# A change to a kernel

A Trainium2 kernel in raw Bass. Each change is traced through the code before it is run; then its result is given, and at the end why.

## The inputs

From the reference program:

~~~python
kernel_name = 'mk_seq_postln_d2_jaxref_r8_02b5e2'
~~~

The reference program's inputs, by name, type and shape:

~~~text
L0_attn_x: float32 [4, 256, 256]
L0_attn_wq: float32 [256, 256]
L0_attn_wk: float32 [256, 256]
L0_attn_wv: float32 [256, 256]
L0_attn_wo: float32 [256, 256]
L0_attn_fq1_w: float32 [16, 16]
L0_attn_fq1_b: float32 [16]
L0_attn_fq2_w: float32 [16, 16]
L0_attn_fq2_b: float32 [16]
L0_attn_fk1_w: float32 [16, 16]
L0_attn_fk1_b: float32 [16]
L0_attn_fk2_w: float32 [16, 16]
L0_attn_fk2_b: float32 [16]
L0_attn_norm_w: float32 [16]
L0_ffn_W_gate: float32 [16, 256]
L0_ffn_W_qkv: float32 [768, 256]
L1_attn_qkv_w: float32 [6144, 256]
L1_attn_out_w: float32 [256, 2048]
L1_attn_gate_w: float32 [2048, 256]
L1_attn_norm_w: float32 [2048]
L1_ffn_norm1_w: float32 [256]
L1_ffn_norm2_w: float32 [256]
L1_ffn_wq: float32 [256, 2048]
L1_ffn_wk: float32 [256, 512]
L1_ffn_wv: float32 [256, 512]
L1_ffn_wo: float32 [2048, 256]
L1_ffn_gate_w: float32 [256, 8]
L1_ffn_w1: float32 [8, 256, 512]
L1_ffn_w3: float32 [8, 256, 512]
L1_ffn_w2: float32 [8, 512, 256]
~~~

## The kernel

This version passes the check below. Parts that the changes do not touch are left out, as marked.

~~~python
from contextlib import ExitStack
import numpy as np
import concourse.bass as bass
from concourse import mybir
F32 = mybir.dt.float32
F32R = mybir.dt.float32r
BF16 = mybir.dt.bfloat16
ALU = mybir.AluOpType
ACT = mybir.ActivationFunctionType
X = mybir.AxisListType.X
P = 128
LEAD = 8
EPS = 1e-5
BATCH, SEQ, D = 4, 256, 256
TOK = BATCH * SEQ
NT = TOK // P
KD = D // P
TPB = SEQ // P
CAUSAL = 384
H0, HD0 = 16, 16
H1, HD1 = 32, 64
PAIRS = H1 // 2
HQ, HKV, HDQ = 16, 4, 128
GROUP = HQ // HKV
EXPERTS, FF = 8, 512
# ... lines 26 to 31 left out
class Core:
    def __init__(self, nc, dram, out, ctx):
        self.nc, self.dram, self.out, self.ctx = nc, dram, out, ctx
        self.ps = ctx.enter_context(nc.psum_tensor("ps", [P, 8, 512], F32))
# ... lines 36 to 39 left out
        self.ident = self.consts[:, C_IDENT:C_IDENT + P]
        self.tri = self.consts[:, C_TRI:C_TRI + CAUSAL]
        self.parity = self.consts[:, C_PAR:C_PAR + 2]
        self.iota = self.consts[:, C_IOTA:C_IOTA + 16]
        self.ident16 = self.tile(ctx, "ident16", [P, P], BF16)
        self.neg16 = self.tile(ctx, "neg16", [P, CAUSAL], BF16)
# ... lines 46 to 48 left out
        self.scratch = self.tile(ctx, "scratch", [P, NT, D])
# ... lines 50 to 55 left out
    def tile(self, ctx, name, shape, dt=F32):
        return ctx.enter_context(self.nc.sbuf_tensor(name, shape, dt))
    def sems(self, ctx, prefix, names):
        return [self.ctx.enter_context(self.nc.semaphore(f"{prefix}_{n}")) for n in names.split()]
    def cleared_sems(self, names):
        return [self.spent.pop(0) for _ in names.split()]
def give_lead(eng, sems):
    for s in sems:
        eng.sem_inc(s, LEAD)
def need(eng, sem, value):
    if value > 0:
        eng.wait_ge(sem, value)
class Chain:
    def __init__(self, eng, sem, base=0):
        self.eng, self.sem, self.base, self.n = eng, sem, base, 0
    def __call__(self, ins):
        self.n += 1
        ins.then_inc(self.sem, 1)
        self.eng.wait_ge(self.sem, self.base + self.n)
# ... lines 75 to 82 left out
def keep_warm(c, pe, out, n):
    for _ in range(n):
        pe.matmul(out, c.warm16[:, 0:P], c.warm16[:, 0:out.shape[1]], start=True, stop=True)
def layer0_linear_attention(c):
    nc, ps = c.nc, c.ps
    QUADS = 4
    KEPT = 5
    ROWS = 32
    with ExitStack() as ctx:
        def sb(name, shape, dt=F32):
            return c.tile(ctx, "a_" + name, shape, dt)
# ... lines 94 to 99 left out
        q_all = sb("q_all", [P, KD, TOK])
# ... lines 101 to 106 left out
        o_sb = sb("o_sb", [P, 2, 512])
# ... lines 108 to 113 left out
        pe_sems = p_ps, map_ps, s_ps, pv_ps, o_turned, on_turned, wo_ps = c.sems(ctx, "a", "p_ps map_ps s_ps pv_ps o_turned on_turned wo_ps")
        dve_sems = x_split, w_hi, w_split, made16, f_ready, sm_ready, sum_ready, var_ready, r_ready, on_ready, y_ready, bias_ready = c.sems(
            ctx, "a", "x_split w_hi w_split made16 f_ready sm_ready sum_ready var_ready r_ready on_ready y_ready bias_ready")
        act_sems = x_hi, p_ready, second_ready, o_ready, sq_ready, sd_ready, oT_ready = c.sems(
# ... lines 118 to 133 left out
        def _(sp):
# ... lines 135 to 146 left out
        def _(pool):
# ... lines 148 to 153 left out
        def _(dve):
# ... lines 155 to 169 left out
            def masks(b, quad):
                n = QUADS * b + quad
                dve.wait_ge(s_ps, n + 1)
                need(dve, pv_ps, n - KEPT + 1)
                for two in range(2):
                    dve.tensor_tensor(s_m[:, n % KEPT, 2 * two:2 * two + 2, :], ps[:, 2 + 2 * two:4 + 2 * two, 0:CAUSAL],
                                      c.tri.unsqueeze(1).broadcast_to((P, 2, CAUSAL)), ALU.mult).then_inc(sm_ready, 1)
# ... lines 177 to 190 left out
            def add(b):
# ... lines 192 to 225 left out
        def _(act):
# ... lines 227 to 230 left out
            def projected(n):
                kind, half, m = order[n]
                act.wait_ge(p_ps, n + 1)
                if kind == V:
                    dst = v_all[:, 4 * half + 2 * m:4 * half + 2 * m + 2, :].rearrange("p t d -> p (t d)")
                else:
                    dst = (q_all, k_all)[kind][:, m, half * 512:(half + 1) * 512]
# ... lines 238 to 287 left out
        def _(pe):
            def project(n):
# ... lines 290 to 299 left out
                else:
                    cols, tok = slice(m * P, (m + 1) * P), slice(half * 512, (half + 1) * 512)
# ... lines 302 to 312 left out
            def scores(b, quad):
                par, m = quad // 2, quad % 2
                n = QUADS * b + quad
                tok, late = slice(b * SEQ, (b + 1) * SEQ), slice(b * SEQ + P, (b + 1) * SEQ)
                if n == 0:
                    pe.wait_ge(f_ready, seconds(len(mapped)))
                need(pe, sm_ready, 2 * n)
                groups = [(ps[:, 2 + g, :], slice(ROWS * g, ROWS * (g + 1))) for g in range(4)]
                for bank, rows in groups:
                    pe.matmul(bank[:, 0:SEQ], k_map[rows, m, b * SEQ:b * SEQ + P], q_par[rows, par, m, tok], start=True, stop=True)
                for bank, rows in groups:
                    mm = pe.matmul(bank[:, SEQ:CAUSAL], k_map[rows, m, late], q_par[rows, par, m, late], start=True, stop=True)
                mm.then_inc(s_ps, 1)
            def values(b, quad):
                par, m = quad // 2, quad % 2
                n = QUADS * b + quad
                pe.wait_ge(p_ready, 9 + b)
                if quad == 0:
                    need(pe, on_ready, TPB * b)
                if quad == 2:
                    need(pe, oT_ready, b)
                pe.wait_ge(sm_ready, 2 * n + 2)
                out = ps[:, 6 + quad // 2, quad % 2 * SEQ:(quad % 2 + 1) * SEQ]
                heads = [(out[ROWS * g:ROWS * g + HD0, :], slice((8 * m + 2 * g + par) * HD0, (8 * m + 2 * g + par + 1) * HD0)) for g in range(4)]
                for g, (o, h) in enumerate(heads):
                    pe.matmul(o, v_all[:, TPB * b, h], s_m[:, n % KEPT, g, 0:SEQ], start=True, stop=False)
                for g, (o, h) in enumerate(heads):
                    mm = pe.matmul(o[:, P:SEQ], v_all[:, TPB * b + 1, h], s_m[:, n % KEPT, g, SEQ:CAUSAL], start=False, stop=True)
                mm.then_inc(pv_ps, 1)
            def turn(b):
                pe.wait_ge(o_ready, 2 * b + 2)
                for t in range(TPB):
                    for j in range(QUADS):
                        mm = pe.transpose(ps[:, 6 + t, j * P:(j + 1) * P], o_sb[:, j // 2, j % 2 * SEQ + t * P:j % 2 * SEQ + (t + 1) * P], c.ident)
                    mm.then_inc(o_turned, 1)
            def turn_back(b):
                pe.wait_ge(on_ready, TPB * (b + 1))
# ... lines 350 to 373 left out
            pe.wait_ge(p_ready, 12)
# ... lines 375 to 399 left out
def normalise(c, tag, src, dst, rms=False, turned=None, weight=None, store=False, following=None, rms_too=None):
    nc, ps = c.nc, c.ps
    with ExitStack() as ctx:
        def sb(name, shape, dt=F32):
            return c.tile(ctx, f"{tag}_{name}", shape, dt)
# ... lines 405 to 414 left out
        if not c.norm_sems:
            c.norm_sems = c.sems(ctx, "norm", names)
# ... lines 417 to 420 left out
        def _(pool):
# ... lines 422 to 424 left out
        def _(sp):
# ... lines 426 to 429 left out
            if store:
                for t in range(NT):
                    sp.wait_ge(n_ready, so["n_ready"] + t + 1)
                    sp.dma_start(c.out[:, t, :], dst[:, t, :]).then_inc(stored, 16)
                sp.wait_ge(stored, so["stored"] + 16 * NT)
        @block.vector
        def _(dve):
            if rms:
                dve.wait_ge(stat_done, so["stat_done"] + NT)
                dve.tensor_scalar(var[:], sd[:], 1.0 / D, EPS, ALU.mult, ALU.add).then_inc(var_ready, 1)
            else:
# ... lines 441 to 446 left out
                dve.tensor_scalar(var[:], mv[:, :, 1], EPS, None, ALU.add).then_inc(var_ready, 1)
            dve.wait_ge(sd_ready, so["sd_ready"] + 1)
            dve.reciprocal(rstd[:], sd[:]).then_inc(rstd_ready, 1)
            dve.wait_ge(rstd_ready, so["rstd_ready"] + 1)
            if rms_too is not None:
# ... lines 452 to 456 left out
                dve.tensor_scalar(rstd2[:], var[:], EPS, None, ALU.add).then_inc(var_ready, 1)
                dve.wait_ge(sd_ready, so["sd_ready"] + 2)
                dve.reciprocal(rstd2[:], sd[:]).then_inc(rstd_ready, 1)
# ... lines 460 to 464 left out
            for t in range(NT if rms_too is None else 0):
                if rms:
                    dve.tensor_scalar(dst[:, t, :], src[:, t, :], rstd[:, t:t + 1], None, ALU.mult).then_inc(n_ready, 1)
                else:
                    dve.tensor_scalar(dst[:, t, :], src[:, t, :], mv[:, t, 0:1], rstd[:, t:t + 1], ALU.subtract, ALU.mult).then_inc(n_ready, 1)
            if turned in ("split", "both"):
                for n in range(4):
                    half, k = n // 2, n % 2
                    dve.wait_ge(hi_ready, so["hi_ready"] + n + 1)
                    cols = slice(half * 512, (half + 1) * 512)
                    if weight is None:
                        dve.tensor_tensor(c.xTl[:, k, cols], ps[:, n, :], c.xTh[:, k, cols].bitcast(F32), ALU.subtract).then_inc(lo_ready, 1)
                    else:
                        dve.scalar_tensor_tensor(c.xTl[:, k, cols], ps[:, n, :], wcol[:, k:k + 1], c.xTh[:, k, cols].bitcast(F32),
                                                 ALU.mult, ALU.subtract).then_inc(lo_ready, 1)
        @block.scalar
        def _(act):
# ... lines 482 to 488 left out
            if rms_too is not None:
                act.wait_ge(var_ready, so["var_ready"] + 2)
                act.activation(sd[:], rstd2[:], ACT.Sqrt).then_inc(sd_ready, 1)
                for t in range(NT):
                    act.activation(dst[:, t, :], src[:, t, :], ACT.Identity, scale=rstd[:, t:t + 1], bias=shift[:, t:t + 1])
            if weight is not None:
                act.wait_ge(w_in, so["w_in"] + 16)
            for n in range(4 if turned else 0):
                half, k = n // 2, n % 2
                act.wait_ge(turn_ps, so["turn_ps"] + n + 1)
                if turned == "both":
                    act.activation(c.xT[:, k, half * 512:(half + 1) * 512], ps[:, n, :], ACT.Copy)
                to = (c.xT if turned == "whole" else c.xTh)[:, k, half * 512:(half + 1) * 512]
                if weight is None:
                    act.activation(to, ps[:, n, :], ACT.Copy).then_inc(hi_ready, 1)
                else:
                    act.activation(to, ps[:, n, :], ACT.Copy, scale=wcol[:, k:k + 1]).then_inc(hi_ready, 1)
        @block.tensor
        def _(pe):
            if turned:
                keep_warm(c, pe, ps[:, 7, :], 20)
            for n in range(4 if turned else 0):
                half, k = n // 2, n % 2
                pe.wait_ge(n_ready, so["n_ready"] + 4 * half + 4)
                for t in range(4):
                    mm = pe.transpose(ps[:, n, t * P:(t + 1) * P], (dst if rms_too is None else rms_too)[:, 4 * half + t, k * P:(k + 1) * P], c.ident)
                mm.then_inc(turn_ps, 1)
            if turned:
                keep_warm(c, pe, ps[:, 7, :], 10)
        raised = {"stat_done": NT, "mean_done": 0 if rms else NT, "var_ready": 2 if rms_too is not None else 1,
                  "sd_ready": 2 if rms_too is not None else 1, "rstd_ready": 5 if rms_too is not None else 1,
                  "n_ready": NT,
                  "w_in": 16 if weight is not None else 0, "turn_ps": 4 if turned else 0, "hi_ready": 4 if turned else 0,
                  "lo_ready": 4 if turned in ("split", "both") else 0, "stored": 16 * NT if store else 0}
        c.norm_counts = {n: so[n] + raised[n] for n in raised}
# ... lines 524 to 533 stand in the diff
        wh, wl = c.wh_gated, c.wl_gated
# ... lines 535 to 562 stand in the diff
                sp.sem_clear(sem)
# ... lines 564 to 589 stand in the diff
            dve.tensor_tensor(top, emax, erec, ALU.mult)
            link(dve.tensor_tensor(eq, e, wide(emax), ALU.is_equal))
            link(dve.scalar_tensor_tensor(cand, eq, -16.0, c.iota.unsqueeze(1).broadcast_to((P, NT, H0)), ALU.mult, ALU.add))
# ... lines 593 to 761 stand in the diff
        def sb(name, shape, dt=F32):
            return c.tile(ctx, "d_" + name, shape, dt)
        self.c = c
        self.stage = sb("stage", [P, self.PROJ + D + 1])
        self.wh = sb("wh", [P, KD, 3 * P], F32R)
        self.wl = sb("wl", [P, KD, 3 * P], F32R)
        self.stage_v = sb("stage_v", [P, KD, 2, P])
        self.wvh = sb("wvh", [P, KD, 2, P], F32R)
        self.wvl = sb("wvl", [P, KD, 2, P], F32R)
        self.wo = sb("wo", [P, D])
        self.wo_hi = sb("wo_hi", [P, D], F32R)
        self.wo_lo = sb("wo_lo", [P, D], F32R)
        self.nought = sb("nought", [P, 1])
        self.qk_in, self.g_in, self.v_in, self.o_in, self.zeroed = c.sems(ctx, "d", "qk_in g_in v_in o_in zeroed")
        self.qk_high, self.qk_split, self.g_high, self.g_split, self.v_high, self.v_split, self.o_scaled, self.o_high, self.o_split = c.sems(
            ctx, "d", "qk_high qk_split g_high g_split v_high v_split o_scaled o_high o_split")
    def projections(self, tile, cols):
        return tile.rearrange("p (k n) -> p k n", k=KD)[:, :, cols]
    def load_qk(self, sp, n):
        cols = slice(0, 2 * P)
        source = self.projections(self.c.dram["w_decay"][n % PAIRS][:, 0:self.PROJ], cols)
        sp.dma_start(self.projections(self.stage[:, 0:self.PROJ], cols), source).then_inc(self.qk_in, 16)
    def load_g(self, sp, n):
        cols = slice(2 * P, 3 * P)
        source = self.projections(self.c.dram["w_decay"][n % PAIRS][:, 0:self.PROJ], cols)
        sp.dma_start(self.projections(self.stage[:, 0:self.PROJ], cols), source).then_inc(self.g_in, 16)
    def load_v(self, sp, n):
        for j in range(2):
            source = self.projections(self.c.dram["w_decay"][(2 * n + j) % PAIRS][:, 0:self.PROJ], slice(3 * P, 4 * P))
            sp.dma_start(self.stage_v[:, :, j, :], source).then_inc(self.v_in, 16)
    def load_o(self, sp, n):
        sp.dma_start(self.stage[:, self.PROJ:], self.c.dram["w_decay"][n % PAIRS][:, self.PROJ:]).then_inc(self.o_in, 16)
    def split_qk(self, pool, n):
# ... lines 795 to 797 left out
        pool.tensor_tensor(wh, qk, self.nought[:].unsqueeze(1).broadcast_to((P, KD, 2 * P)), ALU.add).then_inc(self.qk_high, 1)
        pool.wait_ge(self.qk_high, n + 1)
        pool.tensor_tensor(wl, qk, wh.bitcast(F32), ALU.subtract).then_inc(self.qk_split, 1)
    def split_g(self, pool, n):
# ... lines 802 to 804 left out
        pool.tensor_tensor(wh, g, self.nought[:].unsqueeze(1).broadcast_to((P, KD, P)), ALU.add).then_inc(self.g_high, 1)
        pool.wait_ge(self.g_high, n + 1)
        pool.tensor_tensor(wl, g, wh.bitcast(F32), ALU.subtract).then_inc(self.g_split, 1)
    def split_v(self, pool, n):
        stage, wh, wl = (t[:].rearrange("p k j n -> p (k j n)") for t in (self.stage_v, self.wvh, self.wvl))
        pool.wait_ge(self.v_in, 32 * (n + 1))
        pool.tensor_tensor(wh, stage, self.nought[:].broadcast_to((P, KD * 2 * P)), ALU.add).then_inc(self.v_high, 1)
        pool.wait_ge(self.v_high, n + 1)
        pool.tensor_tensor(wl, stage, wh.bitcast(F32), ALU.subtract).then_inc(self.v_split, 1)
    def split_o(self, pool, n):
        wo, norm_w = self.stage[:, self.PROJ:self.PROJ + D], self.stage[:, self.PROJ + D:].broadcast_to((P, D))
        pool.wait_ge(self.o_in, 16 * (n + 1))
        pool.tensor_tensor(self.wo[:], wo, norm_w, ALU.mult).then_inc(self.o_scaled, 1)
        pool.wait_ge(self.o_scaled, n + 1)
        pool.tensor_tensor(self.wo_hi[:], self.wo[:], self.nought[:].broadcast_to((P, D)), ALU.add).then_inc(self.o_high, 1)
        pool.wait_ge(self.o_high, n + 1)
        pool.tensor_tensor(self.wo_lo[:], self.wo[:], self.wo_hi[:].bitcast(F32), ALU.subtract).then_inc(self.o_split, 1)
    def high_o(self, act, n):
        act.wait_ge(self.o_in, 16 * (n + 1))
        act.activation(self.wo_hi[:], self.stage[:, self.PROJ:self.PROJ + D], ACT.Copy, scale=self.stage[:, self.PROJ + D:]).then_inc(self.o_high, 1)
# ... lines 825 to 840 left out
def layer1_decay_attention(c, pre, following):
    nc, ps = c.nc, c.ps
    HALF = TOK // 2
    STEPS = 2 * PAIRS
    with ExitStack() as ctx:
        def sb(name, shape, dt=F32):
            return c.tile(ctx, "d_" + name, shape, dt)
# ... lines 848 to 850 left out
        decay = sb("decay", [P, 2, CAUSAL])
        q_T = sb("q_T", [P, HALF])
# ... lines 853 to 855 left out
        s_m = sb("s_m", [P, 2, 4, CAUSAL])
        sq = sb("sq", [P, HALF])
        sq_sum = sb("sq_sum", [P, TOK])
# ... lines 859 to 864 left out
        (decay_in,) = c.sems(ctx, "d", "decay_in")
        qk_ps, v_ps, g_ps, s_ps, pv_ps, op_ps, ss_ps = c.sems(ctx, "d", "qk_ps v_ps g_ps s_ps pv_ps op_ps ss_ps")
        sm_ready, og_ready, out_lo, qk_lo, var_ready, rs_ready = c.sems(ctx, "d", "sm_ready og_ready out_lo qk_lo var_ready rs_ready")
        qk_out, v_out, g_out, out_hi, qk_hi, sq_ready, acc_out, sd_ready = c.sems(ctx, "d", "qk_out v_out g_out out_hi qk_hi sq_ready acc_out sd_ready")
        sq_added, zeros = c.sems(ctx, "d", "sq_added zeros")
# ... lines 870 to 872 left out
        def _(sp):
# ... lines 874 to 878 left out
            for s in range(STEPS):
                if s + 2 < STEPS:
# ... lines 881 to 895 left out
        def _(pool):
# ... lines 897 to 901 left out
            for s in range(STEPS + 1):
# ... lines 903 to 911 left out
                if s >= 1:
                    cols = slice((s - 1) // PAIRS * HALF, ((s - 1) // PAIRS + 1) * HALF)
                    pool.wait_ge(sq_ready, s)
                    pool.tensor_tensor(sq_sum[:, cols], sq_sum[:, cols], sq[:], ALU.add).then_inc(sq_added, 1)
        @block.vector
        def _(dve):
            def low_queries(s):
                dve.wait_ge(qk_hi, 2 * s + 1)
                dve.tensor_tensor(q_lo, q_T[:], q_hi.bitcast(F32), ALU.subtract).then_inc(qk_lo, 1)
# ... lines 921 to 923 left out
            def mask(s, b):
                dve.wait_ge(s_ps, 2 * s + b + 1)
# ... lines 926 to 928 left out
                dve.tensor_tensor(s_m[:, s % 2, 2 * b:2 * b + 2, :], ps[:, 2 + 2 * b:4 + 2 * b, 0:CAUSAL], decay[:], ALU.mult).then_inc(sm_ready, 1)
            def gate_out(s):
                dve.wait_ge(pv_ps, s + 1)
                dve.wait_ge(g_out, s + 1)
                need(dve, out_hi, s)
                dve.scalar_tensor_tensor(gated[:], gate[:, s % 2, :], 1.0, ps[:, VALUES_OF, :], ALU.add, ALU.mult).then_inc(og_ready, 1)
# ... lines 935 to 938 left out
            def variance(half):
                cols = slice(4 * half, 4 * half + 4)
                dve.wait_ge(ss_ps, half + 1)
                dve.tensor_scalar(stat[:, 0, cols], ps[:, 3, 0:4], 1.0 / (H1 * HD1), EPS, ALU.mult, ALU.add).then_inc(var_ready, 1)
            def scale(half):
                cols = slice(4 * half, 4 * half + 4)
# ... lines 945 to 979 left out
        def _(act):
# ... lines 981 to 990 left out
            def root(half):
                cols = slice(4 * half, 4 * half + 4)
# ... lines 993 to 1032 left out
        def _(pe):
# ... lines 1034 to 1047 left out
            def values_in(j):
# ... lines 1049 to 1053 left out
                for t in (2 * b, 2 * b + 1):
                    cols = slice(first + t * P, first + (t + 1) * P)
# ... lines 1056 to 1062 left out
            def scores(s):
                pe.wait_ge(qk_lo, 2 * s + 2)
                pe.wait_ge(v_out, s + 1)
                for b in range(2):
                    heads = [(ps[:, 2 + 2 * b + h, :], slice(h * HD1, (h + 1) * HD1)) for h in range(2)]
                    queries, late = slice(b * SEQ, (b + 1) * SEQ), slice(b * SEQ + P, (b + 1) * SEQ)
                    for n, (k, q) in enumerate(((k_hi, q_lo), (k_lo, q_hi), (k_hi, q_hi))):
                        for bank, rows in heads:
                            pe.matmul(bank[:, 0:SEQ], k[rows, b, :], q[rows, queries], start=(n == 0), stop=(n == 2))
                    for bank, rows in heads:
                        mm = pe.matmul(bank[:, SEQ:CAUSAL], k_T[rows, late], q_T[rows, late], start=True, stop=True)
                    mm.then_inc(s_ps, 1)
            def values(s):
                need(pe, sq_ready, s)
                pe.wait_ge(v_out, 2 * (s // 2) + 2)
                for b in range(2):
                    pe.wait_ge(sm_ready, 2 * s + b + 1)
                    outs = [ps[r:r + HD1, VALUES_OF, b * SEQ:(b + 1) * SEQ] for r in (0, HD1)]
                    for n, out in enumerate(outs):
                        pe.matmul(out, v[:, s // 2 % 2, TPB * b, s % 2, n * HD1:(n + 1) * HD1], s_m[:, s % 2, 2 * b + n, 0:SEQ], start=True, stop=False)
                    for n, out in enumerate(outs):
                        mm = pe.matmul(out[:, P:SEQ], v[:, s // 2 % 2, TPB * b + 1, s % 2, n * HD1:(n + 1) * HD1], s_m[:, s % 2, 2 * b + n, SEQ:CAUSAL], start=False, stop=True)
                mm.then_inc(pv_ps, 1)
# ... lines 1086 to 1124 left out
        def sb(name, shape, dt=F32):
            return c.tile(ctx, "e_" + name, shape, dt)
# ... lines 1127 to 1149 left out
def layer1_grouped_attention(c, pre, spent):
    nc, ps = c.nc, c.ps
    PIECES = 1 + GROUP
    with ExitStack() as ctx:
        def sb(name, shape, dt=F32):
            return c.tile(ctx, "e_" + name, shape, dt)
# ... lines 1156 to 1162 left out
        q_T = sb("q_T", [P, 2, TOK])
        by_cos = sb("by_cos", [P, 2, 512])
        by_sin = sb("by_sin", [P, 2, 512])
        neg_max = sb("neg_max", [P, 4, 2])
        sums = sb("sums", [P, 4, 2])
        rsum = sb("rsum", [P, 4, 2])
        probs = sb("probs", [P, 4, CAUSAL])
        probsT = sb("probsT", [P, 2, CAUSAL])
        o_hi = sb("o_hi", [P, 2, SEQ], F32R)
        o_lo = sb("o_lo", [P, 2, SEQ], F32R)
        table = sb("table", [P, 1])
        stage_in, wo_in = c.sems(ctx, "e", "stage_in wo_in")
        pe_sems = proj_ps, v_ps, s_ps, t_ps, pv_ps, wo_ps = c.sems(ctx, "e", "proj_ps v_ps s_ps t_ps pv_ps wo_ps")
        dve_sems = w_hi, w_split, turned_ps, nm_ready, rs_ready, v_copied, pT_ready, wo_high, wo_split, o_low = c.sems(
            ctx, "e", "w_hi w_split turned_ps nm_ready rs_ready v_copied pT_ready wo_high wo_split o_low")
        act_sems = v_ready, p_ready, o_high = c.sems(ctx, "e", "v_ready p_ready o_high")
        pool_sems = roped, pn_ready = c.sems(ctx, "e", "roped pn_ready")
        block = ctx.enter_context(nc.Block())
        ITEMS = GROUP * BATCH
# ... lines 1182 to 1187 left out
        at = {key: n for n, key in enumerate(ring)}
# ... lines 1189 to 1206 left out
        def _(sp):
# ... lines 1208 to 1215 left out
        def _(pool):
            give_lead(pool, pool_sems)
            def rotate(key, count, slot):
                pool.wait_ge(turned_ps, count)
                dst = k_T[:, half_of(key)] if key[0] == "k" else q_T[:, key[1] // 2 % 2, half_of(key)]
# ... lines 1221 to 1236 left out
        def _(dve):
# ... lines 1238 to 1400 left out
TILE = 256
TILES = (2 * TOK + EXPERTS * (TILE - 1)) // TILE
SLOTS = TILES * TILE
# ... lines 1404 to 1406 left out
        def sb(name, shape, dt=F32):
            return c.tile(ctx, "f_" + name, shape, dt)
        self.c = c
        self.rows = c.nc.dram_tensor("slot_rows", (SLOTS, D), F32).ap()
# ... lines 1411 to 1430 left out
def layer1_experts(c, pre):
    nc, ps = c.nc, c.ps
    W1, W3, W2, WC = pre.W1, pre.W3, pre.W2, pre.WC
    FT = FF // P
    PARTS = (slice(W1, W3), slice(W3, W2), slice(W2, WC))
    GATHERS = 4
    with ExitStack() as ctx:
        def sb(name, shape, dt=F32):
            return c.tile(ctx, "f_" + name, shape, dt)
# ... lines 1440 to 1445 left out
        earlier = sb("earlier", [P, EXPERTS + 1, EXPERTS])
# ... lines 1447 to 1450 left out
        picked = sb("picked", [P, 2, NT, EXPERTS])
# ... lines 1452 to 1456 left out
        table = sb("table", [P, 1])
# ... lines 1458 to 1460 left out
        rows = sb("rows", [P, TILES, 2, D])
# ... lines 1462 to 1476 left out
        z_ps, lg_ps, rank_ps, t_ps, a_ps, b_ps, y_ps = c.cleared_sems("z_ps lg_ps rank_ps t_ps a_ps b_ps y_ps")
        chain, hot_ready, slots_ready, expert_ready, d_ready, p_ready, w_split, x_low, h_ready, lo_ready, y_out, var_ready, rstd_ready, n_ready = c.cleared_sems(
            "chain hot_ready slots_ready expert_ready d_ready p_ready w_split x_low h_ready lo_ready y_out var_ready rstd_ready n_ready")
        z_copied, ex_ready, w_high, x_high, silu_ready, hi_ready, sd_ready = c.cleared_sems("z_copied ex_ready w_high x_high silu_ready hi_ready sd_ready")
# ... lines 1481 to 1705 left out
            def turn(j):
                rows_landed(pe, j)
                need(pe, x_low, KD * (j - 1))
                for k in range(KD):
                    for h in range(2):
                        at = k * TILE + h * P
                        mm = pe.transpose(ps[:, 6 + j % 2, at:at + P], rows[:, j, h, k * P:(k + 1) * P], c.ident)
                mm.then_inc(t_ps, 1)
# ... lines 1714 to 1762 left out
    ident = np.eye(P)
# ... lines 1764 to 1768 left out
    par = np.stack([(np.arange(P) // HD0 % 2 == n) * float(HD0) ** -0.5 for n in range(2)], axis=1)
    iota = np.tile(np.arange(16.0), (P, 1))
# ... lines 1771 to 1838 left out
~~~

## The check

Each version is built for the chip and then run in the instruction-level simulator with its race detector on. The run must end, and the outputs must be finite and agree with the reference within bounds. A version can fail by a data race, a semaphore race, a deadlock, NaN or inf, wrong values, a read of memory that it has not written, or a refusal by the build. The simulator fills memory that was never written with NaN and refuses most reads of bytes that still belong to an earlier tile. The race detector takes semaphore waits and drains, with what follows from them, as order. Queue order serves between TensorE's matmuls and transposes, except in the row-tile case below; on another engine it does not order a compute instruction's write after an earlier compute instruction's read, whatever the distance. It also counts as data races, when nothing orders them, two engines on one PSUM bank and 32-partition quadrant, reads included; two matmuls from different row tiles of one tiling mode into one bank and quadrant; and two Pool instructions in which different Q7 cores both read or both write the same 16 partitions, the cores being counted from each operand's start partition. A wait on an engine's compute instruction covers its earlier compute instructions. Most reads of SBUF or PSUM bytes last written under another tensor's name are refused, padding included.

## Change 1, to the kernel above

~~~diff
--- before.py
+++ after.py
@@ -524,10 +524,12 @@
 def layer0_gated_attention(c, following):
     nc, ps = c.nc, c.ps
     QKV = 3 * D
-    SLOTS = 2
-    ITEMS = SLOTS * H0
-    QUADS = ITEMS // 4
-    PAD = 32
+    ROWS = PAD = 32
+    SPREAD = P + HD0
+    PER = H0 // 2
+    STEPS = BATCH * PER
+    QUADS = STEPS // 2
+    KEPT, KEPT_T = 3, 4
     with ExitStack() as ctx:
         def sb(name, shape, dt=F32):
             return c.tile(ctx, "g_" + name, shape, dt)
@@ -535,28 +537,32 @@
         z_T = sb("z_T", [H0, TOK])
         gate = sb("gate", [P, 6, NT, H0])
         gstat = sb("gstat", [P, 6, NT])
-        picked = sb("picked", [P, 2, H0, HD0])
-        k_tok = sb("k_tok", [P, NT, HD0])
-        v_pad = sb("v_pad", [P, NT, PAD])
-        k_pad = c.scratch[:].rearrange("p t (a n) -> p t a n", a=2)
-        k_rows = sb("k_rows", [P, 8, TOK])
+        picked = sb("picked", [P, 2, 2, H0, HD0])
+        kv_tok = sb("kv_tok", [P, NT, 2, PAD])
+        k_pad = sb("k_pad", [P, NT, 2 * SPREAD])
+        k_par = sb("k_par", [P, 2, TOK])
         q_all = c.xT
-        q_T = sb("q_T", [P, SLOTS, KD, SEQ])
-        v_seq = sb("v_seq", [P, SLOTS, TPB, PAD])
-        neg_max = sb("neg_max", [P, 4, 2])
-        probs = sb("probs", [P, 4, CAUSAL])
-        probsT = sb("probsT", [P, 8, CAUSAL])
+        neg_max = sb("neg_max", [P, 4, 2, 2])
+        probs = sb("probs", [P, KEPT, 2, CAUSAL])
+        probsT = sb("probsT", [P, KEPT_T, 2, CAUSAL])
         o_sb = sb("o_sb", [P, 2, 512])
         o_tok = sb("o_tok", [P, 2, H0, HD0])
         rsum = sb("rsum", [P, 2, H0])
-        table = sb("table", [P, 1])
-        pool_sems = (padded,) = c.sems(ctx, "g", "padded")
-        pe_sems = z_ps, lg_ps, kv_ps, q_ps, kT_ps, s_ps, t_ps, pv_ps, o_turned = c.sems(
+        (padded,) = c.sems(ctx, "g", "padded")
+        z_ps, lg_ps, kv_ps, q_ps, kT_ps, s_ps, t_ps, pv_ps, o_turned = c.sems(
             ctx, "g", "z_ps lg_ps kv_ps q_ps kT_ps s_ps t_ps pv_ps o_turned")
-        dve_sems = z_ready, picked_ps, k_ready, copied, nm_ready, pT_ready, rs_ready, o_scaled, kT_copied, chain = c.sems(
-            ctx, "g", "z_ready picked_ps k_ready copied nm_ready pT_ready rs_ready o_scaled kT_copied chain")
-        act_sems = z_copied, e_ready, q_ready, kT_ready, p_ready, o_ready = c.sems(ctx, "g", "z_copied e_ready q_ready kT_ready p_ready o_ready")
+        z_ready, picked_ps, kv_ready, nm_ready, pT_ready, rs_ready, o_scaled, chain = c.sems(
+            ctx, "g", "z_ready picked_ps kv_ready nm_ready pT_ready rs_ready o_scaled chain")
+        z_copied, e_ready, q_ready, k_ready, kT_ready, p_ready, o_ready = c.sems(
+            ctx, "g", "z_copied e_ready q_ready k_ready kT_ready p_ready o_ready")
         block = ctx.enter_context(nc.Block())
+        def banks(n):
+            return 2 * (n % 2)
+        def heads(n):
+            quad, par = n % PER // 2, n % 2
+            return [(4 * quad + par, par, 2 * (quad % 2), quad // 2), (4 * quad + par + 2, par, 2 * (quad % 2) + 1, quad // 2)]
+        def out_bank(b, t):
+            return ps[:, 0 if b == BATCH - 1 and t == 1 else 7, :]
         @block.sync
         def _(sp):
             for sem in c.spent:
@@ -564,26 +570,23 @@
             following.load(sp)
         @block.gpsimd
         def _(pool):
-            give_lead(pool, pool_sems)
-            pool.memset(c.scratch[:], 0.0).then_inc(padded, 1)
-            pool.memset(v_pad[:], 0.0).then_inc(padded, 1)
-            pool.wait_ge(padded, LEAD + 2)
-            pool.memset(v_pad[:, :, HD0:HD0 + 1], 1.0).then_inc(padded, 1)
-            pool.memset(k_rows[:], 0.0).then_inc(padded, 1)
+            pool.memset(kv_tok[:], 0.0).then_inc(padded, 1)
+            pool.memset(k_pad[:], 0.0).then_inc(padded, 1)
+            pool.wait_ge(padded, 1)
+            pool.memset(kv_tok[:, :, 1, HD0:HD0 + 1], 1.0).then_inc(padded, 1)
             following.prepare(pool)
         @block.vector
         def _(dve):
-            give_lead(dve, dve_sems)
-            link = Chain(dve, chain, LEAD)
+            link = Chain(dve, chain)
             z, e, cand, one_hot, top_hot, eq = (gate[:, n] for n in range(6))
             nmax, esum, emax, erec, top, first = (gstat[:, n] for n in range(6))
             def wide(a):
                 return a.unsqueeze(2).broadcast_to((P, NT, H0))
-            dve.wait_ge(lg_ps, LEAD + 1)
+            dve.wait_ge(lg_ps, 1)
             logits = ps[:, 0, 0:NT * H0].rearrange("p (t h) -> p t h", t=NT)
             link(dve.tensor_reduce(nmax, logits, X, ALU.max, negate=True))
             dve.tensor_tensor(z, logits, wide(nmax), ALU.add).then_inc(z_ready, 1)
-            dve.wait_ge(e_ready, LEAD + 1)
+            dve.wait_ge(e_ready, 1)
             dve.tensor_reduce(esum, e, X, ALU.add)
             link(dve.tensor_reduce(emax, e, X, ALU.max))
             link(dve.reciprocal(erec, esum))
@@ -593,169 +596,182 @@
             link(dve.tensor_reduce(first, cand, X, ALU.min))
             link(dve.tensor_tensor(one_hot, cand, wide(first), ALU.is_equal))
             link(dve.tensor_tensor(top_hot, one_hot, wide(top), ALU.mult))
-            dve.wait_ge(padded, LEAD + 3)
+            dve.wait_ge(padded, 3)
+            def pick(t):
+                dve.wait_ge(kv_ps, t + 1)
+                kv = ps[:, 5 + t % 3, :].rearrange("p (a h d) -> p a h d", a=2, h=H0)
+                for a, hot in enumerate((one_hot, top_hot)):
+                    mul = dve.tensor_tensor(picked[:, t % 2, a], kv[:, a], hot[:, t, :].unsqueeze(2).broadcast_to((P, H0, HD0)), ALU.mult)
+                mul.then_inc(picked_ps, 1)
+            def gather(t):
+                dve.wait_ge(picked_ps, t + 1)
+                dve.tensor_reduce(kv_tok[:, t, :, 0:HD0], picked[:, t % 2].rearrange("p a h d -> p a d h"), X, ALU.add).then_inc(kv_ready, 1)
+            def maxima(n):
+                dve.wait_ge(s_ps, n + 1)
+                need(dve, p_ready, n - 3)
+                pair = ps[:, banks(n):banks(n) + 2, :]
+                dve.tensor_reduce(neg_max[:, n % 4, 0], pair[:, :, 0:P], X, ALU.max, negate=True)
+                dve.tensor_reduce(neg_max[:, n % 4, 1], pair[:, :, P:CAUSAL], X, ALU.max, negate=True).then_inc(nm_ready, 1)
+            def copy_turned(n):
+                dve.wait_ge(t_ps, n + 1)
+                need(dve, pv_ps, (n - KEPT_T) // 2 + 1)
+                dve.tensor_copy(probsT[:, n % KEPT_T], ps[:, 4:6, 0:CAUSAL]).then_inc(pT_ready, 1)
+            def outputs(b, t):
+                seq = TPB * b + t
+                turned = out_bank(b, t).rearrange("p (h r) -> p h r", h=H0)
+                dve.wait_ge(o_turned, seq + 1)
+                dve.reciprocal(rsum[:, t, :], turned[:, :, HD0]).then_inc(rs_ready, 1)
+                dve.wait_ge(rs_ready, seq + 1)
+                dve.tensor_tensor(o_tok[:, t], turned[:, :, 0:HD0], rsum[:, t, :].unsqueeze(2).broadcast_to((P, H0, HD0)), ALU.mult).then_inc(o_scaled, 1)
+                dve.wait_ge(o_scaled, seq + 1)
+                dve.tensor_tensor(c.y[:, seq, :], o_tok[:, t].rearrange("p h d -> p (h d)"), c.x[:, seq, :], ALU.add)
             for t in range(NT):
-                dve.wait_ge(kv_ps, LEAD + t + 1)
-                kv = ps[:, 5 + t % 3, :].rearrange("p (a h d) -> p a h d", a=2, h=H0)
-                dve.tensor_tensor(picked[:, 0], kv[:, 0], one_hot[:, t, :].unsqueeze(2).broadcast_to((P, H0, HD0)), ALU.mult)
-                dve.tensor_tensor(picked[:, 1], kv[:, 1], top_hot[:, t, :].unsqueeze(2).broadcast_to((P, H0, HD0)), ALU.mult).then_inc(picked_ps, 1)
-                dve.wait_ge(picked_ps, LEAD + t + 1)
-                dve.tensor_reduce(v_pad[:, t, 0:HD0], picked[:, 1].rearrange("p h d -> p d h"), X, ALU.add)
-                link(dve.tensor_reduce(k_tok[:, t, :], picked[:, 0].rearrange("p h d -> p d h"), X, ALU.add))
-                for par in range(2):
-                    dst = k_pad[:, t, par, :].rearrange("p (g r) -> p g r", g=4)[:, :, par * HD0:(par + 1) * HD0]
-                    dve.tensor_copy(dst, k_tok[:, t, :].unsqueeze(1).broadcast_to((P, 4, HD0))).then_inc(k_ready, 1)
-            dve.wait_ge(padded, LEAD + 4)
-            for n in range(4):
-                half, par = n // 2, n % 2
-                dve.wait_ge(kT_ps, LEAD + n + 1)
-                for g in range(2, 4) if half else ():
-                    rows = slice(32 * g, 32 * g + 32)
-                    dve.tensor_copy(k_rows[rows, 2 * g + par, half * 512:(half + 1) * 512], ps[rows, 1 + n, :]).then_inc(kT_copied, 1)
-            with dve.Fori(0, BATCH // SLOTS) as i:
-                dve.wait_ge(pv_ps, LEAD + QUADS * i)
-                for u in range(SLOTS):
-                    s = SLOTS * i + u
-                    dve.tensor_scalar(q_T[:, u], q_all[:, :, bass.ds(s * SEQ, SEQ)], 1.0, None, ALU.mult)
-                    dve.tensor_scalar(v_seq[:, u], v_pad[:, bass.ds(s * TPB, TPB), :], 1.0, None, ALU.mult).then_inc(copied, 1)
-                for n in range(ITEMS + 9):
-                    if n < ITEMS:
-                        dve.wait_ge(s_ps, LEAD + ITEMS * i + n + 1)
-                        dve.wait_ge(p_ready, LEAD + ITEMS * i + n - 3)
-                        dve.tensor_reduce(neg_max[:, n % 4, 0:1], ps[:, n % 3, 0:P], X, ALU.max, negate=True)
-                        dve.tensor_reduce(neg_max[:, n % 4, 1:2], ps[:, n % 3, P:CAUSAL], X, ALU.max, negate=True).then_inc(nm_ready, 1)
-                    m = n - 3
-                    if 0 <= m < ITEMS:
-                        dve.wait_ge(t_ps, LEAD + ITEMS * i + m + 1)
-                        dve.wait_ge(pv_ps, LEAD + QUADS * i + m // 4 - 1)
-                        dve.tensor_copy(probsT[:, m % 8, :], ps[:, 3 + m % 2, 0:CAUSAL]).then_inc(pT_ready, 1)
-                    for u in range(SLOTS):
-                        for t, at in enumerate((22, 24)):
-                            if n == H0 * u + at:
-                                seq = TPB * (SLOTS * i + u) + t
-                                turned = ps[:, 5, :].rearrange("p (h r) -> p h r", h=H0)
-                                dve.wait_ge(o_turned, LEAD + seq + 1)
-                                dve.reciprocal(rsum[:, t, :], turned[:, :, HD0]).then_inc(rs_ready, 1)
-                                dve.wait_ge(rs_ready, LEAD + seq + 1)
-                                dve.tensor_tensor(o_tok[:, t], turned[:, :, 0:HD0], rsum[:, t, :].unsqueeze(2).broadcast_to((P, H0, HD0)), ALU.mult).then_inc(o_scaled, 1)
-                                dve.wait_ge(o_scaled, LEAD + seq + 1)
-                                tile = bass.ds(seq, 1)
-                                dve.tensor_tensor(c.y[:, tile, :], o_tok[:, t].rearrange("p h d -> p (h d)").unsqueeze(1), c.x[:, tile, :], ALU.add)
+                pick(t)
+                gather(t)
+            for n in range(STEPS + 2):
+                if n < STEPS:
+                    maxima(n)
+                if n >= 2:
+                    copy_turned(n - 2)
+                for b in range(BATCH - 1):
+                    if n in (PER * b + 12, PER * b + 14):
+                        outputs(b, (n - PER * b - 12) // 2)
+            for t in range(TPB):
+                outputs(BATCH - 1, t)
         @block.scalar
         def _(act):
-            give_lead(act, act_sems)
             for n in range(2):
-                act.wait_ge(z_ps, LEAD + n + 1)
+                act.wait_ge(z_ps, n + 1)
                 act.activation(z_T[:, n * 512:(n + 1) * 512], ps[0:H0, 5 + n, :], ACT.Copy).then_inc(z_copied, 1)
-            act.wait_ge(z_ready, LEAD + 1)
+            act.wait_ge(z_ready, 1)
             act.activation(gate[:, 1], gate[:, 0], ACT.Exp).then_inc(e_ready, 1)
             for n in range(4):
-                act.wait_ge(q_ps, LEAD + n + 1)
+                act.wait_ge(q_ps, n + 1)
                 act.activation(q_all[:, n // 2, n % 2 * 512:(n % 2 + 1) * 512], ps[:, 1 + n, :], ACT.Copy, scale=float(HD0) ** -0.5).then_inc(q_ready, 1)
-            act.wait_ge(padded, LEAD + 4)
-            for n in range(4):
-                half, par = n // 2, n % 2
-                act.wait_ge(kT_ps, LEAD + n + 1)
-                for g in range(2 if half else 4):
-                    rows = slice(32 * g, 32 * g + 32)
-                    act.activation(k_rows[rows, 2 * g + par, half * 512:(half + 1) * 512], ps[rows, 1 + n, :], ACT.Copy).then_inc(kT_ready, 1)
-            with act.Fori(0, BATCH // SLOTS) as i:
-                act.activation(table[:], c.iota[:, 0:1], ACT.Exp)
-                for n in range(ITEMS + 5):
-                    if n < ITEMS:
-                        act.wait_ge(nm_ready, LEAD + ITEMS * i + n + 1)
-                        act.wait_ge(t_ps, LEAD + ITEMS * i + n - 3)
-                        for b, cols in enumerate((slice(0, P), slice(P, CAUSAL))):
-                            ex = act.activation(probs[:, n % 4, cols], ps[:, n % 3, cols], ACT.Exp, bias=neg_max[:, n % 4, b:b + 1])
-                        ex.then_inc(p_ready, 1)
-                    for u in range(SLOTS):
-                        for half, at in enumerate((12, 20)):
-                            if n == H0 * u + at:
-                                act.wait_ge(pv_ps, LEAD + QUADS * i + 4 * u + 2 * half + 2)
-                                act.wait_ge(o_turned, LEAD + TPB * (SLOTS * i + u))
-                                act.activation(o_sb[:, half, :], ps[:, 6 + half, :], ACT.Copy).then_inc(o_ready, 1)
+            def spread_keys(t):
+                act.wait_ge(kv_ready, t + 1)
+                dst = k_pad[:, t].rearrange("p (a n) -> p a n", a=2)[:, :, 0:P].rearrange("p a (g r) -> p a g r", g=4)[:, :, :, 0:HD0]
+                for par in range(2):
+                    act.activation(dst[:, par], kv_tok[:, t, 0, 0:HD0].unsqueeze(1).broadcast_to((P, 4, HD0)), ACT.Copy).then_inc(k_ready, 1)
+            def turned_keys(half, par):
+                act.wait_ge(kT_ps, 2 * half + par + 1)
+                act.activation(k_par[:, par, half * 512:(half + 1) * 512], ps[:, 7 if half else 2 + par, :], ACT.Copy).then_inc(kT_ready, 1)
+            def exps(n):
+                need(act, t_ps, n - KEPT + 1)
+                act.wait_ge(nm_ready, n + 1)
+                for t, cols in enumerate((slice(0, P), slice(P, CAUSAL))):
+                    for i in range(2):
+                        ex = act.activation(probs[:, n % KEPT, i, cols], ps[:, banks(n) + i, cols], ACT.Exp, bias=neg_max[:, n % 4, t, i:i + 1])
+                ex.then_inc(p_ready, 1)
+            def copy_out(half):
+                act.wait_ge(pv_ps, 2 * half + 2)
+                need(act, o_turned, half // 2 * TPB)
+                act.activation(o_sb[:, half % 2, :], ps[:, 6, :], ACT.Copy).then_inc(o_ready, 1)
+            for t in range(4):
+                spread_keys(t)
+            for par in range(2):
+                turned_keys(0, par)
+            for t in range(4, NT):
+                spread_keys(t)
+            for n in range(STEPS):
+                exps(n)
+                if n in (3, 5):
+                    turned_keys(1, (n - 3) // 2)
+                if n >= 6 and (n - 6) % 4 == 0:
+                    copy_out((n - 6) // 4)
+            copy_out(2 * BATCH - 1)
         @block.tensor
         def _(pe):
-            give_lead(pe, pe_sems)
             for n in range(2):
                 half = slice(n * 512, (n + 1) * 512)
                 split_product(pe, ps[0:H0, 5 + n, :], lambda k: wh[:, k, QKV:], lambda k: wl[:, k, QKV:],
                               lambda k: c.xTh[:, k, half], lambda k: c.xTl[:, k, half], range(KD)).then_inc(z_ps, 1)
             for n in range(4):
                 if n == 1:
-                    pe.wait_ge(z_copied, LEAD + 2)
+                    pe.wait_ge(z_copied, 2)
                     for t in range(NT):
                         mm = pe.transpose(ps[:, 0, t * H0:(t + 1) * H0], z_T[:, t * P:(t + 1) * P], c.ident[0:H0, 0:H0])
                     mm.then_inc(lg_ps, 1)
                 m, half = n // 2, slice(n % 2 * 512, (n % 2 + 1) * 512)
                 split_product(pe, ps[:, 1 + n, :], lambda k: wh[:, k, m * P:(m + 1) * P], lambda k: wl[:, k, m * P:(m + 1) * P],
                               lambda k: c.xTh[:, k, half], lambda k: c.xTl[:, k, half], range(KD)).then_inc(q_ps, 1)
+            def turn_keys(half, par):
+                pe.wait_ge(k_ready, 2 * 4 * (half + 1))
+                if half and par:
+                    pe.wait_ge(kT_ready, 2 * half + 1)
+                for tile in range(4):
+                    mm = pe.transpose(ps[:, 7 if half else 2 + par, tile * P:(tile + 1) * P], k_pad[:, 4 * half + tile, par * P:(par + 1) * P], c.ident)
+                mm.then_inc(kT_ps, 1)
+            def masks(n):
+                need(pe, p_ready, n - 1)
+                for i in range(2):
+                    pe.matmul(ps[:, banks(n) + i, 0:CAUSAL], c.ident16[:], c.neg16[:], start=True, stop=False)
+            def turn(n):
+                pe.wait_ge(p_ready, n + 1)
+                need(pe, pT_ready, n)
+                for i in range(2):
+                    for k in range(3):
+                        mm = pe.transpose(ps[:, 4 + i, k * P:(k + 1) * P], probs[:, n % KEPT, i, k * P:(k + 1) * P], c.ident)
+                mm.then_inc(t_ps, 1)
+            def scores(n):
+                at = n // PER * SEQ
+                pair = [(ps[:, banks(n) + i, :], slice(ROWS * g, ROWS * (g + 1)), par, m) for i, (_, par, g, m) in enumerate(heads(n))]
+                for bank, rows, par, m in pair:
+                    pe.matmul(bank[:, P:CAUSAL], q_all[rows, m, at + P:at + SEQ], k_par[rows, par, at:at + SEQ], start=False, stop=False)
+                for bank, rows, par, m in pair:
+                    mm = pe.matmul(bank[:, 0:P], q_all[rows, m, at:at + P], k_par[rows, par, at:at + P], start=False, stop=True)
+                mm.then_inc(s_ps, 1)
+            def values(quad):
+                pe.wait_ge(pT_ready, 2 * quad + 2)
+                need(pe, o_ready, quad // 2)
+                b = quad // 4
+                out = ps[:, 6, quad % 2 * SEQ:(quad % 2 + 1) * SEQ]
+                kept = [((2 * quad + q % 2) % KEPT_T, q // 2) for q in range(4)]
+                for q, (slot, i) in enumerate(kept):
+                    pe.matmul(out[PAD * q:PAD * (q + 1), :], kv_tok[:, TPB * b, 1, :], probsT[:, slot, i, 0:SEQ], start=True, stop=False)
+                for q, (slot, i) in enumerate(kept):
+                    mm = pe.matmul(out[PAD * q:PAD * (q + 1), P:SEQ], kv_tok[:, TPB * b + 1, 1, :], probsT[:, slot, i, SEQ:CAUSAL],
+                                   start=False, stop=True)
+                mm.then_inc(pv_ps, 1)
+            def turn_outputs(b, t):
+                pe.wait_ge(o_ready, 2 * b + 2)
+                need(pe, o_scaled, TPB * b + (0 if b == BATCH - 1 else t))
+                for j in range(4):
+                    mm = pe.transpose(out_bank(b, t)[:, j * P:(j + 1) * P], o_sb[:, j // 2, j % 2 * SEQ + t * P:j % 2 * SEQ + (t + 1) * P], c.ident)
+                mm.then_inc(o_turned, 1)
             for t in range(NT):
                 tok = slice(t * P, (t + 1) * P)
                 if t >= 3:
-                    pe.wait_ge(picked_ps, LEAD + t - 2)
+                    pe.wait_ge(picked_ps, t - 2)
                 split_product(pe, ps[:, 5 + t % 3, :], lambda k: c.xTh[:, k, tok], lambda k: c.xTl[:, k, tok],
                               lambda k: wh[:, k, D:QKV], lambda k: wl[:, k, D:QKV], range(KD)).then_inc(kv_ps, 1)
-                if t >= NT - 2:
-                    half = t - (NT - 2)
-                    pe.wait_ge(q_ready, LEAD + 4)
-                    if half:
-                        keep_warm(c, pe, ps[:, 0, :], 20)
-                    pe.wait_ge(k_ready, LEAD + NT * (half + 1))
+                if t == NT - 2:
+                    pe.wait_ge(q_ready, 4)
                     for par in range(2):
-                        for tile in range(4):
-                            mm = pe.transpose(ps[:, 1 + 2 * half + par, tile * P:(tile + 1) * P], k_pad[:, 4 * half + tile, par, :], c.ident)
-                        mm.then_inc(kT_ps, 1)
-            keep_warm(c, pe, ps[:, 0, :], 8)
-            pe.wait_ge(kT_ready, LEAD + 12)
-            pe.wait_ge(kT_copied, LEAD + 4)
-            pe.wait_ge(picked_ps, LEAD + NT)
-            with pe.Fori(0, BATCH // SLOTS) as i:
-                def scores(n):
-                    u, h = n // H0, n % H0
-                    m, rows = h // 8, k_rows[:, h % 8, :]
-                    bank = ps[:, n % 3, :]
-                    if h == 0:
-                        pe.wait_ge(copied, LEAD + SLOTS * i + u + 1)
-                    pe.wait_ge(p_ready, LEAD + ITEMS * i + (n - 2 if n >= 3 else 0))
-                    pe.matmul(bank[:, 0:CAUSAL], c.ident16[:], c.neg16[:], start=True, stop=False)
-                    pe.matmul(bank[:, 0:P], q_T[:, u, m, 0:P], rows[:, bass.ds((SLOTS * i + u) * SEQ, P)], start=False, stop=False)
-                    pe.matmul(bank[:, P:CAUSAL], q_T[:, u, m, P:SEQ], rows[:, bass.ds((SLOTS * i + u) * SEQ, SEQ)], start=False, stop=True).then_inc(s_ps, 1)
-                def turn(n):
-                    pe.wait_ge(p_ready, LEAD + ITEMS * i + n + 1)
-                    pe.wait_ge(pT_ready, LEAD + ITEMS * i + n - 1)
-                    for b in range(3):
-                        mm = pe.transpose(ps[:, 3 + n % 2, b * P:(b + 1) * P], probs[:, n % 4, b * P:(b + 1) * P], c.ident)
-                    mm.then_inc(t_ps, 1)
-                def values(quad):
-                    u, j = quad // 4, quad % 4
-                    pe.wait_ge(pT_ready, LEAD + ITEMS * i + 4 * quad + 4)
-                    if j % 2 == 0:
-                        pe.wait_ge(o_ready, LEAD + 2 * (SLOTS * i + u) + j // 2 - 1)
-                    out = ps[:, 6 + j // 2, j % 2 * SEQ:(j % 2 + 1) * SEQ]
-                    for q in range(4):
-                        pe.matmul(out[PAD * q:PAD * (q + 1), :], v_seq[:, u, 0, :], probsT[:, (4 * quad + q) % 8, 0:SEQ], start=True, stop=False)
-                    for q in range(4):
-                        mm = pe.matmul(out[PAD * q:PAD * (q + 1), P:SEQ], v_seq[:, u, 1, :], probsT[:, (4 * quad + q) % 8, SEQ:CAUSAL],
-                                       start=False, stop=True)
-                    mm.then_inc(pv_ps, 1)
-                def turn_outputs(u, t):
-                    pe.wait_ge(o_ready, LEAD + 2 * (SLOTS * i + u) + 2)
-                    pe.wait_ge(o_scaled, LEAD + TPB * (SLOTS * i + u) + t)
-                    for j in range(4):
-                        mm = pe.transpose(ps[:, 5, j * P:(j + 1) * P], o_sb[:, j // 2, j % 2 * SEQ + t * P:j % 2 * SEQ + (t + 1) * P], c.ident)
-                    mm.then_inc(o_turned, 1)
-                keep_warm(c, pe, ps[:, 2, :], 8)
-                for n in range(ITEMS + 9):
-                    if n < ITEMS:
-                        scores(n)
-                    if 2 <= n < ITEMS + 2:
-                        turn(n - 2)
-                    if n >= 7 and (n - 7) % 4 == 0 and (n - 7) // 4 < QUADS:
-                        values((n - 7) // 4)
-                    for u in range(SLOTS):
-                        if n - H0 * u in (21, 23):
-                            turn_outputs(u, (n - H0 * u - 21) // 2)
+                        turn_keys(0, par)
+            pe.wait_ge(kT_ready, 2)
+            for n in range(STEPS + 2):
+                if n == PER * 2:
+                    pe.wait_ge(kT_ready, 4)
+                if n < STEPS:
+                    masks(n)
+                    scores(n)
+                if n == 2:
+                    pe.wait_ge(picked_ps, NT)
+                if n >= 2:
+                    turn(n - 2)
+                if n in (3, 5):
+                    turn_keys(1, (n - 3) // 2)
+                for b in range(BATCH - 1):
+                    if n in (PER * b + 12, PER * b + 14):
+                        turn_outputs(b, (n - PER * b - 12) // 2)
+                if n >= 4 and n % 2 == 0:
+                    values((n - 4) // 2)
+            keep_warm(c, pe, ps[:, 1, :], 4)
+            values(QUADS - 1)
+            keep_warm(c, pe, ps[:, 1, :], 4)
+            for t in range(TPB):
+                turn_outputs(BATCH - 1, t)
 class DecayWeights:
     PROJ = KD * 4 * P
     def __init__(self, c, ctx):
~~~

### Trace

1. Hunks in order.
- Constants: ROWS=PAD=32, SPREAD=144, PER=8, STEPS=32, QUADS=16, KEPT=3, KEPT_T=4.
- Tiles: picked [P,2,2,16,16], new kv_tok [P,8,2,32], k_pad [P,8,288] (was a view of scratch), k_par [P,2,1024], neg_max [P,4,2,2], probs [P,3,2,384], probsT [P,4,2,384]. k_rows, q_T, v_seq, table, k_tok and v_pad go. kv_ready is new, k_ready moves to ACT, LEAD goes. Helpers banks (0 or 2), heads, out_bank (7, or 0 for b=3, t=1).
- Pool: three memsets raise padded to 3.
- DVE: pick, gather, maxima, copy_turned (banks 4:6), outputs. The Fori is unrolled.
- ACT: spread_keys, turned_keys (banks 2, 3, 7), exps, copy_out (bank 6).
- PE: turn_keys, masks, 32-row scores, turn (banks 4, 5), values (bank 6), turn_outputs, keep_warm on bank 1.

2. Zero padding. Are kv_tok and k_pad written before use? Pool waits `padded, 1` before the 1.0 column, and DVE waits `padded, 3` before gather. spread_keys follows `kv_ready`, so it follows padded 3 through DVE. The dst offsets are a·144+32g+[0,16). For par=1 these are 144, 176, 208, 240, which are 16+32g inside the window 128:256 that turn_keys reads. The layout matches the old parity placement.

3. pick/gather. pick(t+2) rewrites picked[:, t%2], which gather(t) read on the same engine. gather(t+1) waits picked_ps≥t+2, which is pick(t+1), issued after gather(t), so the wait covers gather(t). That closes the write-after-read.

4. Banks before the loop.
- kv t≥3 waits `picked_ps, t-2`.
- turn_keys(0,·) writes banks 2, 3 after `q_ready, 4`, and needs k_ready 8, which needs kv_ready 4. That comes from kv t=3, already issued, so there is no cycle.
- masks(0) writes banks 0, 1. DVE's logits reads of bank 0 precede pick, and PE has waited picked_ps≥1.
- masks(1) writes banks 2, 3 after `kT_ready, 2`.
- kv t=6 uses bank 5 and t=7 uses bank 6. turn(0) writes banks 4, 5 after `picked_ps, NT` at n=2. values(0) at n=4 and turn_keys(1,0) on bank 7 at n=3 come later still.

5. Score ring. masks(n) waits p_ready≥n-1, which is exps(n-2), the last reader of that bank pair. exps(n-2) waited nm_ready≥n-1, so maxima(n-2) is covered too. maxima and exps on one bank are ordered by nm_ready. neg_max slot n%4 is guarded by p_ready≥n-3. probs slot n%3 is guarded by t_ps≥n-2, which is turn(n-3). turn(n) waits pT_ready≥n, which is copy_turned(n-1). These all close.

6. Row tiles in scores. The Trainium skill, PSUM page, states that different row tiles may not write one bank at the same time without software ordering. Within a step, g=2·(quad%2)+i goes to bank banks(n)+i, so the two row tiles use different banks. Both matmuls into one bank share `rows`. For step n+2 the bank is the same and g changes (n=0: g=0 on bank 0; n=2: g=2 on bank 0). `need(pe, p_ready, n - 1)` follows from s_ps≥n-1, so that pair is ordered. masks is a 128-row matmul, a different tiling mode, so the stated rule does not pair it with scores.

7. Accumulation bits. masks has start=True on columns 0:384 over all 128 partitions, and scores add with start=False. In values, each q writes its own quadrant of bank 6. Quad 2h+1's start clears the bits but not the data of quad 2h, which is already finished.

8. probsT and bank 6. copy_turned(n) needs pv_ps≥(n-4)//2+1. For n=4 and n=5 this is 1, values(0), which read slots 0 and 1. For n=31 it is 14, values(13), which read steps 26 and 27 (slot 3). values(quad) needs o_ready≥quad//2: quad 2 waits copy_out(0), which waited pv_ps≥2. copy_out(half) needs o_turned≥half//2·2, so o_sb is reread before it is rewritten. All ordered.

9. Bank 7.
- turn_keys(1,1) waits `kT_ready, 3`.
- turn_outputs(0,0) at n=12 writes bank 7, last read by turned_keys(1,1) at ACT n=5. It waits o_ready≥2, copy_out(1) at ACT n=10, which covers that read.
- turn_outputs(b,t) needs o_scaled≥2b+t, the previous outputs' last bank read. For b=3 both wait 6. t=1 writes bank 0, last read by exps(30), and turn(31) waited p_ready≥32.
- The final keep_warm writes bank 1 behind the same wait.

10. DVE outputs, same-engine hazards. rsum[:, t] and o_tok[:, t] are rewritten one batch later. The y add of seq has no increment. The next outputs call waits rs_ready≥seq+2 on a later DVE instruction, which covers it before o_tok[:, t] is written at seq+2.

11. Deadlock, run by hand.
- PE n=2: masks(2) needs exps(0), which follows spread_keys(7), which needs kv_ready 8. All kv products are already issued. turn(0) follows.
- DVE n=2: maxima(2), then copy_turned(0). ACT exps(3) needs turn(0) and maxima(3), and then turned_keys(1,0) needs kT_ps 3. PE n=3 gives it after turn(1), which needs only exps(1) and copy_turned(0).
- ACT n=6: copy_out(0) needs values(1). PE n=6 runs masks(6) (p_ready 5), turn(4) (p_ready 5, pT_ready 4), then values(1) (pT_ready 4). None of these needs ACT past exps(4).
- PE n=8: values(2) needs o_ready 1, after exps(6), which is available.
- PE n=12: turn_outputs(0,0) needs copy_out(1) at ACT n=10, which needs values(3) from PE n=10.
- ACT n=14: copy_out(2) needs o_turned 2 and pv_ps 6. PE n=14 runs turn(12), turn_outputs(0,1) (o_scaled 1 from DVE n=12), then values(5). DVE n=12's copy_turned(10) needs pv_ps 4, from PE n=10.
- End: values runs for n=4…32 (quads 0–14), then 15. copy_out runs 0–6 at n=6…30, then 7. copy_out(6) needs o_turned 6 from PE n=30. values(14) needs o_ready 7, which is met. No cycle appears.

12. Values. Head h = 4·quad+par+2i lies in q_all at m=h//8, rows 16·(h%8), which is group g=2·(quad%2)+i with parity par. This matches heads(). In values, q maps to step 2·quad+q%2 and i=q//2, so the head is 4·(quad%4)+q, in order. turn_outputs block j holds heads 4j..4j+3, matching "p (h r)". Batches 2 and 3 read k_par columns 512 onward after `kT_ready, 4` at n=16. probsT columns 0:256 are keys 0 against queries 0:256, and 256:384 are keys 1 against late queries, as values uses them.

13. Removed items. LEAD leaves together with every give_lead, and negative counts go through need. The removed memset of c.scratch could matter only to later users, which are in lines left out. The filling of `c.spent` is also left out. SBUF shrinks, since k_rows (32 KiB) goes.

14. Weighing. No printed access is left unordered, no cycle was found, and the head mapping agrees. The riskiest new access is the 32-row scores returning to a bank with another row group, closed by `need(pe, p_ready, n - 1)`. Next is bank 7, closed by `picked_ps, NT`, `kT_ready`, `o_ready, 2 * b + 2` and o_scaled. The forecast is a pass.

Verdict before the run: it passes the check (chance of passing: 66 in 100).

### Result

The version passed the check. It also gave the right result on a Trainium2 chip.

## Why change 1 passed

A near version failed with a data race:

~~~text
PsumBankConflict: PSUM bank conflict (core 0): Activation READ(ps) and the earlier DVE READ(ps) both use PSUM bank 0, partitions 0-31, and nothing orders them: the earlier instruction is DVE instruction #147 and engine Activation is only synchronized with DVE instructions through #146.
Prior Instruction I-1205 : DVE TensorReduce out=[dt.float32@g_neg_max_set+2:[[16, 128], [1, 2]]] in=[dt.float32@ps_set+128:[[4096, 128], [512, 2], [1, 256]]] op=AluOpType.max axis=AxisListType.X negate=True  update:S[g_nm_ready]++1
[cut]
~~~

From that version to this one:

~~~diff
--- before.py
+++ after.py
@@ -611,5 +611,5 @@
                 need(dve, p_ready, n - 3)
                 pair = ps[:, banks(n):banks(n) + 2, :]
-                dve.tensor_reduce(neg_max[:, n % 4, 0], pair[:, :, 0:P], X, ALU.max, negate=True).then_inc(nm_ready, 1)
+                dve.tensor_reduce(neg_max[:, n % 4, 0], pair[:, :, 0:P], X, ALU.max, negate=True)
                 dve.tensor_reduce(neg_max[:, n % 4, 1], pair[:, :, P:CAUSAL], X, ALU.max, negate=True).then_inc(nm_ready, 1)
             def copy_turned(n):
@@ -630,8 +630,8 @@
                 gather(t)
             for n in range(STEPS + 2):
+                if n < STEPS:
+                    maxima(n)
                 if n >= 2:
                     copy_turned(n - 2)
-                if n < STEPS:
-                    maxima(n)
                 for b in range(BATCH - 1):
                     if n in (PER * b + 12, PER * b + 14):
@@ -659,6 +659,6 @@
             def exps(n):
                 need(act, t_ps, n - KEPT + 1)
+                act.wait_ge(nm_ready, n + 1)
                 for t, cols in enumerate((slice(0, P), slice(P, CAUSAL))):
-                    act.wait_ge(nm_ready, 2 * n + t + 1)
                     for i in range(2):
                         ex = act.activation(probs[:, n % KEPT, i, cols], ps[:, banks(n) + i, cols], ACT.Exp, bias=neg_max[:, n % 4, t, i:i + 1])
@@ -752,6 +752,9 @@
             pe.wait_ge(kT_ready, 2)
             for n in range(STEPS + 2):
+                if n == PER * 2:
+                    pe.wait_ge(kT_ready, 4)
                 if n < STEPS:
                     masks(n)
+                    scores(n)
                 if n == 2:
                     pe.wait_ge(picked_ps, NT)
@@ -760,11 +763,7 @@
                 if n in (3, 5):
                     turn_keys(1, (n - 3) // 2)
-                if n == PER * 2:
-                    pe.wait_ge(kT_ready, 4)
                 for b in range(BATCH - 1):
                     if n in (PER * b + 12, PER * b + 14):
                         turn_outputs(b, (n - PER * b - 12) // 2)
-                if n < STEPS:
-                    scores(n)
                 if n >= 4 and n % 2 == 0:
                     values((n - 4) // 2)
~~~

The tightest place is the score bank pair `ps[:, banks(n):banks(n) + 2, :]`, which DVE reads twice in `maxima` and ACT reads four times in `exps`. The deciding rule comes from the Trainium skill, "PSUM — Partial Sum Buffer". Two engines may not be on one bank and quadrant at once, even when both read and their columns are disjoint.

Here `nm_ready` rises once per step, on the second reduce over `pair[:, :, P:CAUSAL]`. `exps` has `act.wait_ge(nm_ready, n + 1)` ahead of all four activations. By the check's rule that wait also covers the first reduce, so ACT starts after DVE has left both banks.

The near version incremented on both reduces and waited `2 * n + t + 1`, so `t` = 0 was released by the first reduce alone. The message's prior instruction I-1205 is the second reduce: it reads `ps_set+128` with 256 columns over 2 banks and writes `g_neg_max_set+2`. It is DVE instruction #147, while Activation is synchronized only through #146. The ACT instruction is cut from the message; it is likely the Exp over columns 0:P of bank 0. That version on a chip: not run. The skill page reports a collision error and wrong reads for such a pair.

The trace in hindsight. Step 5 decided it with "maxima and exps on one bank are ordered by nm_ready". It did not quote that the single increment sits on the second reduce, which is what makes the claim true. Step 14 ranked the row-group change and bank 7 as the riskiest places and left out this pair, where the near version failed. Step 13 rested on left-out lines for the removed `c.scratch` memset and for `c.spent`. The pass settles both doubts for the check, along with step 6's pairing of `masks` and `scores`.

To carry over. When DVE and ACT both read one PSUM bank in column pieces, check that what the second engine has waited for covers the first engine's last read of that bank, as an increment on that read or on a later compute instruction of the first engine does. Disjoint columns and read-only access do not separate them.
